# A change to a kernel

A Trainium2 kernel in raw Bass. Each change is traced through the code before it is run; then its result is given, and at the end why.

## The inputs

From the reference program:

~~~python
kernel_name = 'mk_gnn_ffn_d2_gnn_r32_84ba40'
~~~

The reference program's inputs, by name, type and shape:

~~~text
x: float32 [3125, 256]
src: int32 [50000]
dst: int32 [50000]
edge_attr_3: float32 [50000, 3]
edge_weight: float32 [50000]
L0_gnn_weight: float32 [256, 256]
L0_gnn_learnable_diag: float32 [256]
L0_gnn_bias: float32 [256]
L0_ffn_gate_w: float32 [256, 16]
L0_ffn_gate_b: float32 [16]
L0_ffn_w1: float32 [16, 256, 512]
L0_ffn_b1: float32 [16, 512]
L0_ffn_w2: float32 [16, 512, 256]
L0_ffn_b2: float32 [16, 256]
L0_ffn_gamma: float32 [256]
L0_ffn_beta: float32 [256]
L1_gnn_W: float32 [256, 256]
L1_gnn_a_src: float32 [8, 32]
L1_gnn_a_dst: float32 [8, 32]
L1_gnn_edge_W: float32 [256, 3]
L1_gnn_edge_b: float32 [256]
L1_gnn_bias: float32 [256]
L1_ffn_W1: float32 [256, 1024]
L1_ffn_b1: float32 [1024]
L1_ffn_Wg: float32 [1024, 8]
L1_ffn_bg: float32 [8]
L1_ffn_Wd: float32 [8, 1024, 256]
L1_ffn_bd: float32 [8, 256]
~~~

## The kernel

This version passes the check below. Parts that the changes do not touch are left out, as marked.

~~~python
import concourse.bass as bass
from concourse import mybir
from concourse.alu_op_type import AluOpType as ALU
from contextlib import ExitStack, contextmanager
F32 = mybir.dt.float32
I32 = mybir.dt.int32
BF16 = mybir.dt.bfloat16
ACT = mybir.ActivationFunctionType
AX = mybir.AxisListType.X
P = 128
N = 3125
C = 256
KC = C // P
# ... lines 14 to 16 left out
EP, EJ = 125, 400
EW = EP // 16 * 16
G = 4
GE = G * P
NG = (E + NT * (GE - 1)) // GE
UE, GU, UQ = 2 * P, 2, G // 2
NU = (E + NT * (UE - 1)) // UE
NUG = (NU + GU - 1) // GU
assert NU == NUG * GU
H, D = 8, 32
# ... lines 27 to 34 left out
BG = 4
NB = (NUG + BG - 1) // BG
BC, BU = BG * G, BG * GU
# ... lines 38 to 40 left out
class Chain:
    def __init__(self, eng, sem):
        self.eng, self.sem, self.base, self.n = eng, sem, 0, 0
# ... lines 44 to 47 left out
    def turn(self, i, per):
# ... lines 49 to 54 left out
class Pool_:
# ... lines 56 to 61 left out
    def sem(self, name):
        sem = self.nc.alloc_semaphore(f"{self.tag}_{name}")
        self.ctx.callback(spent.append, sem)
        return sem
# ... lines 66 to 70 left out
def bc(ap, at, n):
    shape = list(ap.shape)
    ap = ap.unsqueeze(at)
    return ap.broadcast_to(shape[:at] + [n] + shape[at:])
# ... lines 75 to 112 left out
def window_columns(link, V, cst, w, size, window, wide):
# ... lines 114 to 122 left out
    link(V.tensor_scalar(wide[:, 0, :], cst["ones"][:], at[:, 0:1], None, ALU.mult))
    return V.tensor_scalar(wide[:, 1, :], cst["ones"][:], start[:, 0:1], None, ALU.mult)
# ... lines 125 to 128 left out
def plan_edges(nc, a, A, cst, ek, rec1, tab1, mtab, mask, seen, buckets, starts, gbs, ewz, x, s_x, mean, scale, unsorted, dump):
    K = NT
    count, before = a.sb("count", [P, 2, K]), a.sb("before", [P, K])
    src, dst, nxt = (a.sb(m, [P, EJ], I32) for m in ("src", "dst", "nxt"))
# ... lines 133 to 136 left out
    wide = [a.sb(f"wide{k}", [P, 2, P]) for k in range(3)]
# ... lines 138 to 146 left out
    s_edge, s_over, s_act, s_std, s_wide, s_row, s_seen = (
        a.sem(m) for m in ("edge", "over", "act", "std", "wide", "row", "seen"))
    s_wn, s_bias, s_turned, s_enc, s_zero, s_split, s_out = (
        a.sem(m) for m in ("wn", "bias", "turned", "enc", "zero", "split", "out"))
    s_src, s_dst, s_in, s_next, s_falls, s_fell, s_clear, s_keys, s_of, s_pos, s_none = (
        a.sem(m) for m in ("src", "dst", "in", "next", "falls", "fell", "clear", "keys", "of", "pos", "none"))
    full = (NT - 1) * P
    with nc.Block() as block:
        @block.scalar
        def _(act):
# ... lines 157 to 160 left out
            act.wait_ge(s_src, 16)
            nc.scalar.copy(rec1[:EP, :, 0], src[:EP]).then_inc(s_of, 1)
# ... lines 163 to 184 left out
            nc.scalar.activation(scale[:], square[:], ACT.Sqrt, bias=eps[:, 0:1], scale=1.0 / C).then_inc(s_std, 1)
# ... lines 186 to 204 left out
        def _(dve):
            link, V = Chain(dve, s_chain), nc.vector
            of = [ek[k][:EP] for k in range(2)]
            dve.wait_ge(s_src, 16)
            link(V.tensor_scalar(part[:EP], src[:EP], 7, None, ALU.arith_shift_right))
# ... lines 210 to 248 left out
            window_columns(link, V, cst, w, GE, cst["ip"][:, 0:1], wide[0]).then_inc(s_wide, 1)
            dve.wait_ge(s_sums, 2)
            dve.wait_ge(s_wide, 1)
            window_ends(link, V, total_ps[1], w, UE)
            window_columns(link, V, cst, w, UE, cst["ip"][:, 0:1], wide[1]).then_inc(s_wide, 1)
            dve.wait_ge(s_wide, 2)
            window_columns(link, V, cst, w, UE, later[:, 0:1], wide[2]).then_inc(s_wide, 1)
# ... lines 256 to 262 left out
            link(V.reciprocal(scale[:], scale[:]))
        @block.tensor
        def _(pe):
# ... lines 266 to 282 left out
            for k, (to, at, rows) in enumerate(((0, 0, NG), (1, 0, P), (1, P, NU - P))):
                pe.wait_ge(s_wide, k + 1)
                for m in range(2):
                    last = nc.tensor.transpose(row_ps[to][:, m * 2 * P + at:m * 2 * P + at + rows], wide[k][0:rows, m, :],
# ... lines 287 to 289 left out
        def _(sp):
            last = (EP - 1) * EJ
            sp.dma_start(src[:EP], A["src"].rearrange("(p j) -> p j", p=EP)).then_inc(s_src, 16)
# ... lines 293 to 322 left out
def order_edges(nc, a, cst, rec, table, mask, seen, unsorted):
# ... lines 324 to 327 left out
    before, count, total, base = (a.sb(m, [P, NT]) for m in ("before", "count", "total", "base"))
# ... lines 329 to 334 left out
    with nc.Block() as block:
        @block.vector
        def _(dve):
            with guarded(dve, only_if):
                link, V = Chain(dve, s_chain), nc.vector
                for d, (shift, K) in enumerate(digits):
# ... lines 341 to 347 left out
                    link(V.tensor_tensor(m, bc(digit[:EP], 1, K), bc(cst["iota"][:EP, 0:K], 2, EJ), ALU.is_equal))
# ... lines 349 to 361 left out
                    link(V.tensor_tensor(s, s, bc(base[:EP, 0:K], 2, EJ), ALU.add))
# ... lines 363 to 404 left out
def message_rows(nc, a, A, cst, n, tab1, starts, buckets, gbs, dump, mtab, etab, segtab, ix1, penn, wts, s_w1, s_wts,
                 x, mean, scale, agg):
    H8 = H
# ... lines 408 to 418 left out
    fields, left = [a.sb(f"fields{s}", [P, BC, PF], BF16) for s in range(2)], a.sb("left", [P, BC, 3])
    rcb = [a.sb(f"rcb{s}", [P, BC, 32], BF16) for s in range(2)]
    prep = a.sb("prep", [P, BC, H8], BF16)
# ... lines 422 to 427 left out
    p_cnt, p_line = p_end[:, P:P + BC], p_end[:, 2 * P:2 * P + P // 2].bitcast(BF16)
    (s_chain, s_ix, s_hot, s_turned, s_hott, s_eth, s_mm, s_rw, s_id, s_go, s_fields, s_rcb, s_rct, s_place, s_prep,
     s_line, s_seg, s_back, s_isend, s_cnt, s_penn, s_clear, s_lines) = (a.sem(m) for m in (
         "chain", "ix", "hot", "turned", "hott", "eth", "mm", "rw", "id", "go", "fields", "rcb", "rct", "place", "prep",
         "line", "seg", "back", "isend", "cnt", "penn", "clear", "lines"))
    s_shift, s_n, s_agg, s_here, s_sum, s_took, s_bias, s_blank = (
        a.sem(m) for m in ("shift", "n", "agg", "here", "sum", "took", "bias", "blank"))
# ... lines 435 to 450 left out
    with nc.Block() as block:
        @block.sync
        def _(sp):
# ... lines 454 to 488 left out
            store_seg(NB - 1)
# ... lines 490 to 496 left out
            for k in range(2):
                sp.wait_ge(s_segst[k], 16 * ((NB - k + 1) // 2))
        @block.vector
        def _(dve):
            link, V = Chain(dve, s_chain), nc.vector
            def records(t):
# ... lines 503 to 508 left out
                V.tensor_tensor(of_unit, of_unit, bc(nbucket[:, gs[0] * GU:(gs[-1] + 1) * GU], 2, UQ),
# ... lines 510 to 533 left out
            def hots(g):
# ... lines 535 to 537 left out
                V.tensor_tensor(et[g % ES][:, 0:G * P].rearrange("p (q d) -> p q d", q=G), bc(cst["iota"][:], 1, G),
                                bc(rows[:, g % SR, :, 1], 2, P), ALU.is_equal).then_inc(s_hot, 1)
            def messages(g):
# ... lines 541 to 543 left out
                V.tensor_tensor(rw[g % RS][:, :, 0:C], p_m[g % 2][:], bc(rows[:, g % SR, :, 6], 2, C), ALU.mult).then_inc(s_rw, 1)
# ... lines 545 to 553 left out
            def counts(t):
                w = len(groups(t)) * G
                dve.wait_ge(s_cnt, t + 1)
                V.tensor_scalar(penn[:, t * BC:t * BC + w], p_cnt[:, 0:w], -1.0, BIG, ALU.add, ALU.mult).then_inc(s_penn, 1)
            def own_rows():
                V.tensor_tensor(shift[:], mean[:], scale[:], ALU.mult).then_inc(s_shift, 1)
                for i in range(OWN):
                    V.tensor_scalar(n[:, i, :], x[:, i, :], mean[:, i:i + 1], scale[:, i:i + 1], ALU.add, ALU.mult).then_inc(s_n, 1)
            def homes(g):
# ... lines 563 to 566 left out
                V.tensor_tensor(hott[g % 2][:], bc(cst["iota"][:], 1, G), bc(low[:, g % 2], 2, P),
# ... lines 568 to 608 left out
        def _(pe):
            T = nc.tensor
            def turn(g):
# ... lines 612 to 665 left out
            for g in range(AHEAD):
                turn(g)
            pe.wait_ge(s_n, NT)
            for g in range(NUG):
                t = g // BG
                products(g)
                if g + AHEAD < NUG:
                    turn(g + AHEAD)
# ... lines 674 to 682 left out
        def _(act):
# ... lines 684 to 692 left out
            def replicate(t):
# ... lines 694 to 699 left out
                S.copy(prep[:, 0:w, :], bc(flat(t)[:, :, 1], 2, H8)).then_inc(s_prep, 1)
# ... lines 701 to 703 left out
                S.copy(rcb[t % 2][:, 0:w, 0:3 * PF].rearrange("p c (i f) -> p c i f", f=PF),
                       bc(fields[t % 2][:, 0:w, :], 2, 3)).then_inc(s_rcb, 1)
# ... lines 706 to 726 left out
            for i in range(OWN, NT):
                S.activation(n[:, i, :], x[:, i, :], ACT.Identity, bias=shift[:, i:i + 1],
                             scale=scale[:, i:i + 1]).then_inc(s_n, 1)
# ... lines 730 to 743 left out
        def _(pool):
# ... lines 745 to 749 left out
            for g in range(NUG):
# ... lines 751 to 753 left out
                pool.sem_inc(s_go, 1)
# ... lines 755 to 761 left out
HW = H * (D + 1)
HR = C + H
HN = C + H
HP = C + 2 * H
# ... lines 766 to 779 left out
class Norm:
# ... lines 781 to 803 left out
    def scale(self, dve, link, V, c):
# ... lines 805 to 809 left out
def nodes0(nc, a, cst, wts, s_wts, x, n, agg, ntab, logits):
    two = range(2)
    xs, xt = [a.sb(f"xs{s}", [P, C]) for s in two], [a.sb(f"xt{s}", [P, C]) for s in two]
    nn, xg = [a.sb(f"nn{s}", [P, TB, C]) for s in two], [a.sb(f"xg{s}", [P, C]) for s in two]
    p_t, p_o, p_g = ([a.ps(f"{m}{s}", [P, 512]) for s in two] for m in ("p_t", "p_o", "p_g"))
# ... lines 815 to 818 left out
    s_store = [a.sem(f"store{s}") for s in two]
    AHEAD, BEHIND = 2, 8
    with nc.Block() as block:
        @block.sync
        def _(sp):
# ... lines 824 to 827 left out
            for k in two:
                sp.wait_ge(s_store[k], 16 * ((TURNS - k + 1) // 2))
        @block.vector
        def _(dve):
# ... lines 832 to 842 left out
            def normalized(c):
                norm.scale(dve, link, V, c)
# ... lines 845 to 849 left out
            def take(c):
                dve.wait_ge(s_l, (c + 1) * TB)
                V.tensor_tensor(logits[:, c * TB:(c + 1) * TB, :], p_l[:, 0:TB * E0].rearrange("p (t e) -> p t e", e=E0),
                                bc(wts["bg"][:], 1, TB), ALU.add).then_inc(s_took, 1)
# ... lines 854 to 870 left out
        def _(pe):
            T = nc.tensor
            def turn(i):
# ... lines 874 to 906 left out
            turn(0)
            for i in range(NT + BEHIND):
                if i + 1 < NT:
                    turn(i + 1)
# ... lines 911 to 939 left out
def gate(nc, tag, cst, logits, K, keys, weights):
    ranks = len(weights)
    with ExitStack() as ctx:
# ... lines 943 to 946 left out
        with nc.Block() as block:
            @block.vector
            def _(dve):
                link, V = Chain(dve, s_chain), nc.vector
                link(V.tensor_scalar(rev[:], cst["iota"][:, 0:K], -1.0, float(K), ALU.mult, ALU.add))
                for r in range(ranks):
                    key = keys[:, r * NT:(r + 1) * NT]
                    link(V.tensor_reduce(top[r][:], logits[:], AX, ALU.max))
                    link(V.tensor_tensor(eq[:], logits[:], bc(top[r][:], 2, K), ALU.is_equal))
                    link(V.tensor_tensor(eq[:], eq[:], bc(rev[:], 1, NT), ALU.mult))
                    link(V.tensor_reduce(key, eq[:], AX, ALU.max))
                    link(V.tensor_scalar(key, key, -1.0, float(K), ALU.mult, ALU.add))
                    if r < ranks - 1:
                        link(V.tensor_tensor(eq[:], bc(cst["iota"][:, 0:K], 1, NT), bc(key, 2, K), ALU.is_equal))
# ... lines 961 to 967 left out
                else:
                    V.tensor_tensor(logits[:], logits[:], bc(top[0][:], 2, K), ALU.subtract).then_inc(s_arg, 1)
# ... lines 970 to 973 left out
            def _(act):
                act.wait_ge(s_arg, 1)
                to = top[1] if ranks == 2 else logits
                nc.scalar.activation(to[:], to[:], ACT.Exp).then_inc(s_exp, 1)
def route(nc, a, cst, keys, ranks, K, S, experts, gather_at, scatter_at, first_load=None):
# ... lines 979 to 982 left out
    before, count, groups, ends, base = (a.sb(m, [P, K]) for m in ("before", "count", "groups", "ends", "base"))
# ... lines 984 to 993 left out
    with nc.Block() as block:
# ... lines 995 to 1005 left out
        def _(dve):
            link, V = Chain(dve, s_chain), nc.vector
            link(V.tensor_tensor(mask[:], bc(keys[:], 1, K), bc(cst["iota"][:, 0:K], 2, J), ALU.is_equal))
# ... lines 1009 to 1022 left out
            link(V.tensor_tensor(seen, seen, bc(base[:], 2, J), ALU.add))
# ... lines 1024 to 1031 left out
            for i in range(PARTS):
# ... lines 1033 to 1035 left out
                link(V.tensor_tensor(to[:, :, 0, :], bc(cst["iota"][:, 0:S], 1, JP), bc(slot[:, js], 2, S), ALU.is_equal))
                link(V.tensor_tensor(to[:, :, 1, :], to[:, :, 0, :], bc(column[:, js], 2, S), ALU.mult))
                link(V.tensor_scalar(to[:, :, 2, :], to[:, :, 0, :], cst["ip"][:, 0:1], None, ALU.mult))
                V.tensor_tensor(hot[i % 2][:], bc(cst["iota"][:], 1, JP), bc(lane[:, js], 2, P), ALU.is_equal).then_inc(s_hot, 1)
            link(V.tensor_tensor(cmp, bc(cst["iota"][0:1, 0:S], 2, K), bc(ends[0:1], 1, S), ALU.is_ge))
# ... lines 1041 to 1063 left out
def run_experts(nc, a, cst, tiles, count, experts, gather_at, scatter_at, rows_table, w1, b1t, FC, w2, b2, func, ytable,
                ready, extra):
    RS = 3
    two, slots = range(2), range(RS)
    HB = (FC * P + 511) // 512
    rows, ys = [a.sb(f"rows{s}", [P, C]) for s in slots], [a.sb(f"ys{s}", [P, C]) for s in slots]
    xt, ht = [a.sb(f"xt{s}", [P, C]) for s in two], [a.sb(f"ht{s}", [P, FC, P]) for s in two]
    turned, y = [a.ps(f"turned{s}", [P, 512]) for s in two], [a.ps(f"y{s}", [P, 512]) for s in two]
    hidden = [a.ps(f"hidden{s}", [P, HB * 512]) for s in two]
    s_turned, s_xt, s_hidden, s_ht, s_y, s_ys, s_go, s_own1, s_bias, s_own2 = (
        a.sem(m) for m in ("turned", "xt", "hidden", "ht", "y", "ys", "go", "own1", "bias", "own2"))
    s_rows, s_out = ([a.sem(f"{m}{s}") for s in slots] for m in ("rows", "out"))
    own1, own2 = a.sb("own1", [P, KC, FC * P]), a.sb("own2", [P, FC, C])
    bias = [a.sb(f"bias{s}", [P, FC]) for s in two]
    s_extra = a.sem("extra")
    with nc.Block() as block:
        @block.gpsimd
        def _(pool):
            def gather(t):
                if t >= RS:
                    pool.wait_ge(s_turned, t - RS + 1)
                    pool.sem_inc(s_go, 1)
# ... lines 1086 to 1088 left out
            def scatter(t):
                pool.wait_ge(s_ys, t + 1)
                pool.sem_inc(s_go, 1)
# ... lines 1092 to 1143 left out
        def _(pe):
            T = nc.tensor
            def turn(t):
# ... lines 1147 to 1172 left out
            turn(0)
            turn(1)
            first_products(0)
            for t in range(tiles):
                if t + 1 < tiles:
                    first_products(t + 1)
                if t + 2 < tiles:
                    turn(t + 2)
# ... lines 1181 to 1204 left out
def last_experts(nc, a, cst, tiles, experts, gather_at, scatter_at, table, w2, b2, out, s_w2, s_old):
    RS, YS = 6, 3
    two = range(2)
    half = FC1 // 2
    rows, ys = [a.sb(f"rows{s}", [P, HT]) for s in range(RS)], [a.sb(f"ys{s}", [P, C]) for s in range(YS)]
    ht, own2, part = [a.sb(f"ht{s}", [P, FC1, P]) for s in two], [a.sb(f"own2{s}", [P, FC1, C]) for s in two], a.sb("part", [P, C])
    turned, y = [a.ps(f"turned{s}", [P, FC1, P]) for s in two], [a.ps(f"y{s}", [P, 512]) for s in two]
    s_turned, s_ht, s_y, s_ys, s_go, s_own2, s_part = (a.sem(m) for m in ("turned", "ht", "y", "ys", "go", "own2", "part"))
    s_rows, s_out = ([a.sem(f"{m}{s}") for s in range(k)] for m, k in (("rows", RS), ("out", YS)))
    with nc.Block() as block:
        @block.gpsimd
        def _(pool):
            def gather(t):
                if t >= RS:
                    pool.wait_ge(s_ys, t - RS + 1)
                    pool.sem_inc(s_go, 1)
# ... lines 1221 to 1223 left out
            def scatter(t):
                pool.wait_ge(s_ys, t + 1)
                pool.sem_inc(s_go, 1)
# ... lines 1227 to 1273 left out
        def _(pe):
            T = nc.tensor
            def turn(t):
# ... lines 1277 to 1293 left out
            turn(0)
            for t in range(tiles):
                if t + 1 < tiles:
                    turn(t + 1)
                products(t)
        @block.scalar
        def _(act):
            S = nc.scalar
            def copy_rows(t):
                for k in two:
# ... lines 1304 to 1310 left out
def nodes1(nc, a, cst, A, wts, s_wts, x, n_table, ytable, wt, hparts, hdram, acc):
    two = range(2)
    got = [[a.sb(f"got{r}{c}", [P, TB, C])[:] for c in range(TURNS)] for r in two]
    got.append([acc[:, c * TB:(c + 1) * TB, 0:C] for c in range(TURNS)])
    n2 = [a.sb(f"n2{s}", [P, TB, C]) for s in two]
    w, av, minus = a.sb("w", [P, KC, HP]), a.sb("av", [P, 2, C]), a.sb("minus", [P, P], BF16)
    tmp, none = a.sb("tmp", [P, KC, C]), a.sb("none", [P, HR])
    xt = [a.sb(f"xt{s}", [P, C]) for s in two]
# ... lines 1319 to 1323 left out
    (s_av, s_chain, s_none, s_pw, s_w, s_wa, s_shift, s_n, s_t, s_xt, s_o, s_row, s_first, s_less, s_second, s_left,
     s_third, s_zero, s_clear, s_minus) = (a.sem(m) for m in (
         "av", "chain", "none", "pw", "w", "wa", "shift", "n", "t", "xt", "o", "row", "first", "less", "second", "left",
         "third", "zero", "clear", "minus"))
    s_got, s_out = [a.sem(f"got{c}") for c in range(TURNS)], [a.sem(f"out{s}") for s in range(4)]
    with nc.Block() as block:
        @block.sync
        def _(sp):
# ... lines 1332 to 1335 left out
            def store(i):
                sp.wait_ge(s_row, i + 1)
                sp.dma_start(hdram[i * P:(i + 1) * P], row[i % 4][:, H:HP]).then_inc(s_out[i % 4], 16)
# ... lines 1339 to 1350 left out
        def _(dve):
# ... lines 1352 to 1361 left out
            def update(c):
                norm.scale(dve, link, V, c)
# ... lines 1364 to 1370 left out
            def offsets(c):
                again.scale(dve, link, V, c)
# ... lines 1373 to 1376 left out
            V.tensor_scalar(minus[:], cst["ident"][:], -1.0, None, ALU.mult).then_inc(s_minus, 1)
            dve.wait_ge(s_av, 32)
            dve.wait_ge(s_w, 1)
            for k, to in ((0, w[:, :, H + C:HP]), (1, w[:, :, 0:H])):
                link(V.tensor_tensor(tmp[:], w[:, :, H:H + C], bc(av[:, k, :], 1, KC), ALU.mult))
                link(V.tensor_reduce(to, tmp[:].rearrange("p k (h d) -> p k h d", d=D), AX, ALU.add))
# ... lines 1383 to 1392 left out
        def _(pe):
            T = nc.tensor
            def turn(i):
# ... lines 1396 to 1410 left out
            def less_first(i):
# ... lines 1412 to 1415 left out
                T.matmul(p_less[i % 2][:, 0:HN], minus[:], hparts[:, i, 0, :], start=False, stop=True).then_inc(s_less, 1)
            def less_second(i):
# ... lines 1418 to 1421 left out
                T.matmul(p_left[0][:, 0:HN], minus[:], hparts[:, i, 0, :], start=False, stop=False)
                T.matmul(p_left[0][:, 0:HN], minus[:], hparts[:, i, 1, :], start=False, stop=True).then_inc(s_left, 1)
# ... lines 1424 to 1428 left out
            pe.wait_ge(s_minus, 1)
            turn(0)
            for i in range(NT + 2):
                if i % TB < TB - 1 and i + 1 < NT:
                    turn(i + 1)
# ... lines 1434 to 1439 left out
                if i % TB == TB - 1 and i + 1 < NT:
                    turn(i + 1)
        @block.scalar
        def _(act):
            S = nc.scalar
            def apply(i):
# ... lines 1446 to 1450 left out
                S.activation(n2[c % 2][:, b, :], x[:, i, :], ACT.Identity, bias=again.mean[:, i:i + 1],
                             scale=again.t0[:, i:i + 1]).then_inc(s_n, 1)
# ... lines 1453 to 1470 left out
            def clear(i):
                S.copy(acc[:, i, :], none[:]).then_inc(s_clear, 1)
            act.wait_ge(s_pw, 1)
            S.copy(w[:, :, H:H + C], p_w[:]).then_inc(s_w, 1)
# ... lines 1475 to 1535 left out
def hidden1(nc, a, cst, A, x, acc, front):
    w2, b2b, logits, s_w2, table = (front[m] for m in ("w2", "b2b", "logits", "s_w2", "table"))
    two = range(2)
    RS, half = 3, FC1 // 2
    w1, b1t = a.sb("w1", [P, KC, F1]), a.sb("b1t", [P, FC1])
    n, hr = [a.sb(f"n{s}", [P, CT, C]) for s in two], [a.sb(f"hr{s}", [P, CT, half * P]) for s in range(RS)]
    den, part = a.sb("den", [P, NT, H]), [a.sb(f"part{s}", [P, C]) for s in two]
    flat, wg, bg = a.sb("flat", [FC1, P]), a.sb("wg", [P, FC1, E1]), a.sb("bg", [P, E1])
    bi = a.sb("bi", [P, C])
    xt, ht = [a.sb(f"xt{s}", [P, KC, CT * P]) for s in two], [a.sb(f"ht{s}", [P, CT * P]) for s in two]
    flip = [a.sb(f"flip{s}", [E1, CT * P]) for s in two]
    p_t, p_h, p_r = ([a.ps(f"{m}{s}", [P, 512]) for s in two] for m in ("p_t", "p_h", "p_r"))
# ... lines 1548 to 1552 left out
    s_kept = [a.sem(f"kept{s}") for s in range(RS)]
    def tiles(c):
        return range(c * CT, min(c * CT + CT, NT))
    def wide(c):
        return len(tiles(c)) * P
    with nc.Block() as block:
        @block.sync
        def _(sp):
# ... lines 1561 to 1573 left out
            def store_units(m):
                lo, hi, at = tiles(m // 2)[0], tiles(m // 2)[-1] + 1, m % 2 * half * P
                sp.wait_ge(s_hr, (m + 1) * half)
                sp.dma_start(table[lo * P:hi * P, at:at + half * P].rearrange("(t p) f -> p t f", p=P),
                             hr[m % RS][:, 0:hi - lo, :]).then_inc(s_kept[m % RS], 16)
# ... lines 1579 to 1586 left out
            for k in range(RS):
                sp.wait_ge(s_kept[k], 16 * ((2 * CTURNS - k + RS - 1) // RS))
        @block.vector
        def _(dve):
            link, V = Chain(dve, s_chain), nc.vector
            sums = acc[:].rearrange("p t (h d) -> p t h d", d=D + 1)
            def node(i):
                to = part[i % 2]
                link(V.tensor_tensor(to[:].rearrange("p (h d) -> p h d", d=D), sums[:, i, :, 0:D],
                                     bc(den[:, i, :], 2, D), ALU.mult))
# ... lines 1597 to 1599 left out
            def normalized(c):
                norm.scale(dve, link, V, c)
# ... lines 1602 to 1605 left out
            def units_back(j):
                c, m, f = j // FC1, j // half, j % half
                dve.wait_ge(s_back, j + 1)
                if f == 0 and m >= RS:
                    dve.wait_ge(s_kept[m % RS], 16 * (m // RS))
                V.tensor_copy(hr[m % RS][:, 0:len(tiles(c)), f * P:(f + 1) * P],
                              p_r[j % 2][:, 0:wide(c)].rearrange("p (t m) -> p t m", m=P)).then_inc(s_hr, 1)
            link(V.tensor_scalar(den[:], sums[:, :, :, D], 1e-10, None, ALU.max))
            link(V.reciprocal(den[:], den[:]))
            dve.wait_ge(s_bi, 16)
            for c in two:
# ... lines 1617 to 1632 left out
            link(V.tensor_tensor(logits[:], p_l[:, 0:NT * E1].rearrange("p (t e) -> p t e", e=E1), bc(bg[:], 1, NT), ALU.add))
        @block.tensor
        def _(pe):
            T = nc.tensor
            def turn(i):
# ... lines 1638 to 1644 left out
            def hidden(j):
# ... lines 1646 to 1649 left out
                for k in range(KC):
                    last = T.matmul(p_h[j % 2][:, 0:wide(c)], w1[:, k, f * P:(f + 1) * P], xt[c % 2][:, k, 0:wide(c)],
# ... lines 1652 to 1661 left out
            def gates(j):
# ... lines 1663 to 1666 left out
                T.matmul(p_g[0:E1, 0:wide(c)], wg[:, f, :], ht[j % 2][:, 0:wide(c)], start=(f == 0),
# ... lines 1668 to 1676 left out
            for i in tiles(0):
                turn(i)
            for j in range(CTURNS * FC1):
                c, f = j // FC1, j % FC1
                hidden(j)
                if c + 1 < CTURNS and f >= 3 and f - 3 < len(tiles(c + 1)):
                    turn(tiles(c + 1)[f - 3])
                if j:
                    turn_units(j - 1)
                    gates(j - 1)
                if c and f == 2:
                    back(c - 1)
            turn_units(CTURNS * FC1 - 1)
            gates(CTURNS * FC1 - 1)
            back(CTURNS - 1)
        @block.scalar
        def _(act):
            S = nc.scalar
            def copy_turned(i):
                c, b = i // CT, i % CT
                act.wait_ge(s_t, i + 1)
                if c >= 2 and b == 0:
                    act.wait_ge(s_h, (c - 1) * FC1)
                S.copy(xt[c % 2][:, :, b * P:(b + 1) * P], p_t[i % 2][:, 0:C].rearrange("p (k m) -> p k m", k=KC)).then_inc(s_xt, 1)
            def units(j):
                c, f = j // FC1, j % FC1
                act.wait_ge(s_h, j + 1)
                if j >= 2:
                    act.wait_ge(s_back, j - 1)
                    act.wait_ge(s_g, j - 1)
                S.activation(ht[j % 2][:, 0:wide(c)], p_h[j % 2][:, 0:wide(c)], ACT.Gelu, bias=b1t[:, f:f + 1]).then_inc(s_ht, 1)
            def flips(c):
                act.wait_ge(s_g, (c + 1) * FC1)
                if c >= 2:
                    act.wait_ge(s_l, c - 1)
                S.copy(flip[c % 2][:, 0:wide(c)], p_g[0:E1, 0:wide(c)]).then_inc(s_flip, 1)
            act.wait_ge(s_b1, 1)
            S.copy(b1t[:], p_l[:, 0:FC1]).then_inc(s_bt, 1)
            act.wait_ge(s_bt, 1)
            norm.root(act, S, 0)
            norm.root(act, S, 1)
            for i in tiles(0):
                copy_turned(i)
            for j in range(CTURNS * FC1):
                c, f = j // FC1, j % FC1
                units(j)
                if c and f == 0:
                    flips(c - 1)
                if f == CT + 2 and c + 2 < CTURNS:
                    norm.root(act, S, c + 2)
                if c + 1 < CTURNS and f >= 3 and f - 3 < len(tiles(c + 1)):
                    copy_turned(tiles(c + 1)[f - 3])
            flips(CTURNS - 1)
def split(link, V, parts, rest, src):
    link(V.tensor_copy(parts[0], src))
    link(V.tensor_tensor(rest, src, parts[0], ALU.subtract))
    link(V.tensor_copy(parts[1], rest))
    link(V.tensor_tensor(rest, rest, parts[1], ALU.subtract))
    link(V.tensor_copy(parts[2], rest))
def attention(nc, a, cst, etab, segtab, ewz, ix1, penn, gb, keep, hparts, hdram, acc, spare):
    RS, SE, TS = 12, 10, 4
    two = range(2)
    LAG = 7
    BK = BU + 1
    ids, turns = a.sb("ids", [P, NB * BU + 1]), [a.sb(f"turns{s}", [P, H * BK + 1], BF16) for s in two]
    minus = a.sb("minus", [P, P])
    tops, ahead = (a.sb(m, [P, H, BK], BF16) for m in ("tops", "ahead"))
    hz = [a.sb(f"hz{s}", [P, ET], BF16) for s in range(SE)]
    seg = [a.sb(f"seg{s}", [P, 2, P], BF16) for s in two]
    hot = [a.sb(f"hot{s}", [P, G, P]) for s in two]
    rows = a.sb("rows", [P, RS, G, HR])
    enc = [a.sb(f"enc{s}", [P, G, C]) for s in two]
    al = [a.sb(f"al{s}", [P, BC, H]) for s in two]
    run, back = a.sb("run", [P, P]), a.sb("back", [P, P], BF16)
    ntop = [a.sb(f"ntop{s}", [P, H, BK], BF16) for s in two]
    fall = [a.sb(f"fall{s}", [P, H]) for s in two]
    total = [a.sb(f"total{s}", [P, HW])[:] for s in two] + [lent[:, 0:HW] for lent in spare]
    ex = [a.sb(f"ex{s}", [P, BC, H]) for s in two]
    msg = [a.sb(f"msg{s}", [P, G, HW]) for s in two]
    p_h = a.ps("p_h", [P, G, C])
    p_z = a.ps("p_z", [P, G, C])
# ... lines 1758 to 1768 stand in the diff
    def hot_of(g, q):
        return hz[g % SE][:, q * P:(q + 1) * P]
    def hott_of(g, q):
        return hz[g % SE][:, (G + q) * P:(G + q + 1) * P]
    with nc.Block() as block:
        @block.sync
        def _(sp):
            for g in range(NUG):
                t = g // BG
                if g % BG == 0:
                    w = len(groups(t)) * G * H
                    if t >= 2:
                        sp.wait_ge(s_rb, t - 1)
                    sp.dma_start(seg[t % 2][0:w], segtab[t, 0:w]).then_inc(s_seg[t % 2], 16)
                if g >= SE:
                    sp.wait_ge(s_wide, g - SE + 1)
                    sp.wait_ge(s_edge, (g - SE) // BG + 1)
                sp.dma_start(hz[g % SE][:], etab[g]).then_inc(s_hz[g % SE], 16)
        @block.gpsimd
        def _(pool):
            for g in range(NUG):
                if g >= RS:
                    pool.wait_ge(s_msg, g - RS + 1)
                for q in range(G):
                    nc.gpsimd.indirect_dma_start(
                        rows[:, g % RS, q, :], None, hdram,
                        bass.IndirectOffsetOnAxis(ap=ix1[:, g, q:q + 1], axis=0)).then_inc(s_rows[g % RS], 16)
        @block.tensor
        def _(pe):
            T = nc.tensor
            own = {}
            def own_tiles(g):
                own[g] = []
                for u in range(g * GU, (g + 1) * GU):
                    b = pe.value_load(gb[0:1, u:u + 1], min_val=0, max_val=NT - 1)
                    own[g].append(hparts[:, bass.ds(b, 1), :, :].rearrange("p a k c -> p (a k) c"))
            def encoders(g):
                pe.wait_ge(s_hz[g % SE], 16 * (g // SE + 1))
                if g:
                    pe.wait_ge(s_enc, g)
                for i in range(G // 2):
                    last = T.matmul(p_z[:, 2 * i:2 * i + 2, :], hz[g % SE][:, 2 * G * P:ET], ewz[:, 2 * i:2 * i + 2, :],
                                    start=True, stop=True)
                last.then_inc(s_z, 1)
            def destinations(g):
                if g:
                    pe.wait_ge(s_prod, g)
                for q in range(G):
                    for k in range(3):
                        last = T.matmul(p_h[:, q, :], hott_of(g, q), own[g][q // UQ][:, k, H:HN], start=(k == 0), stop=(k == 2))
                last.then_inc(s_h, 1)
# ... lines 1820 to 1825 stand in the diff
                        last = T.matmul(p_adst[:, c * H:(c + 1) * H], hott_of(g, q), own[g][q // UQ][:, k, 0:H],
                                        start=(g % BG == 0 and q == 0 and k == 0), stop=False)
                last.then_inc(s_adst, 1)
            def sources(t):
                gs = groups(t)
                w, at = len(gs) * G, slice(gs[0] % RS, gs[0] % RS + len(gs))
                for g in gs:
                    pe.wait_ge(s_rows[g % RS], 16 * G * (g // RS + 1))
                T.matmul(p_adst[:, 0:w * H].rearrange("p (c h) -> p c h", h=H), cst["ident"][:],
                         rows[:, at, :, C:HR].rearrange("p g q h -> p (g q) h"), start=False, stop=True).then_inc(s_src, 1)
            def line(t):
# ... lines 1837 to 1843 stand in the diff
                w = len(groups(t)) * G * H
                pe.wait_ge(s_rb, t + 1)
                T.transpose(p_back[:, 0:w], run[0:w, :], cst["ident"][0:w, 0:w]).then_inc(s_back, 1)
            def tops(t):
                pe.wait_ge(s_backc, t + 1)
                w = len(groups(t)) * G
                T.matmul(a_top[:, 0:w * H].rearrange("p (c h) -> p c h", h=H), cst["identb"][:],
                         bc(penn[:, t * BC:t * BC + w], 2, H), start=True, stop=False)
                for g in groups(t):
                    for q in range(G):
                        c = g % BG * G + q
                        last = T.matmul(a_top[:, c * H:(c + 1) * H], hot_of(g, q), back[:, c * H:(c + 1) * H],
                                        start=False, stop=(c + 1 == w))
                last.then_inc(s_top, 1)
            def edge_tops(t):
                w = len(groups(t)) * G * H
                pe.wait_ge(s_minus, 1)
                pe.wait_ge(s_new, t + 1)
                T.matmul(a_edge[:, 0:w], minus[:], al[t % 2][:].rearrange("p c h -> p (c h)")[:, 0:w], start=True, stop=False)
                for g in groups(t):
                    for q in range(G):
                        c = g % BG * G + q
                        last = T.matmul(a_edge[:, c * H:(c + 1) * H], hott_of(g, q), ntop[t % 2][:, :, g % BG * GU + q // UQ + 1],
                                        start=False, stop=((c + 1) * H == w))
                last.then_inc(s_edge, 1)
            def sums(g):
                pe.wait_ge(s_msg, g + 1)
                pe.wait_ge(s_wide, g + 1)
                pe.wait_ge(s_weight, g + 1)
                for u in range(g * GU, (g + 1) * GU):
                    if u >= 2:
                        pe.wait_ge(s_add, u - 1)
                    for r in range(UQ):
                        q = u % GU * UQ + r
                        last = T.matmul(p_acc[u % 2][:, 0:HW], hot[g % 2][:, q, :], msg[g % 2][:, q, :],
                                        start=(r == 0), stop=(r == UQ - 1))
                    last.then_inc(s_acc, 1)
            own_tiles(0)
            encoders(0)
            destinations(0)
            for s in range(NUG + LAG + 3):
                t, j = s // BG, s % BG
                if j == 0 and 0 < t <= NB:
                    line(t - 1)
                if j == 1 and 0 < t <= NB:
                    tops(t - 1)
                if s < NUG:
                    offsets(s)
                    if j == BG - 1 or s == NUG - 1:
                        sources(t)
                if s + 1 < NUG:
                    own_tiles(s + 1)
                    encoders(s + 1)
                    destinations(s + 1)
                if j == 0 and 0 < t <= NB:
                    turn_back(t - 1)
                if j == 1 and 0 < t <= NB:
                    edge_tops(t - 1)
                if 0 <= s - LAG - 1 < NUG:
                    sums(s - LAG - 1)
        @block.scalar
        def _(act):
            S = nc.scalar
            def encodings(g):
                act.wait_ge(s_z, g + 1)
                if g >= 2:
                    act.wait_ge(s_red, g - 1)
                S.activation(enc[g % 2][:], p_z[:], ACT.Relu).then_inc(s_enc, 1)
# ... lines 1912 to 1918 stand in the diff
                       ex[t % 2][:, j * G:(j + 1) * G, :].unsqueeze(3)).then_inc(s_weight, 1)
            def widen(g):
                act.wait_ge(s_hz[g % SE], 16 * (g // SE + 1))
                if g >= 2:
                    act.wait_ge(s_acc, (g - 1) * GU)
                S.copy(hot[g % 2][:], hz[g % SE][:, 0:G * P].rearrange("p (q d) -> p q d", q=G)).then_inc(s_wide, 1)
            def copy_back(t):
                w = len(groups(t)) * G * H
                act.wait_ge(s_back, t + 1)
                S.copy(back[:, 0:w], p_back[:, 0:w]).then_inc(s_backc, 1)
            def penalties(t):
                if t >= 2:
                    act.wait_ge(s_new, t - 1)
                S.copy(turns[t % 2][:, 0:H * BK].rearrange("p (h k) -> p h k", k=BK)[:, :, 1:BK],
                       bc(ids[:, t * BU:(t + 1) * BU], 1, H)).then_inc(s_turn, 1)
            def falls(t):
                act.wait_ge(s_new, t + 1)
                S.activation(fall[t % 2][:], fall[t % 2][:], ACT.Exp).then_inc(s_fall, 1)
            def keep_totals(g):
                for u in range(g * GU, (g + 1) * GU):
                    b = act.value_load(gb[0:1, u:u + 1], min_val=0, max_val=NT - 1)
                    act.wait_ge(s_add, u + 1)
                    if u:
                        act.wait_ge(s_kept, u)
                    S.copy(acc[:, bass.ds(b, 1), :].rearrange("p a c -> p (a c)"), total[u % TS][:]).then_inc(s_kept, 1)
# ... lines 1944 to 1950 stand in the diff
            for s in range(NUG + LAG + 3):
                t, j = s // BG, s % BG
                if 0 <= s - LAG - 3 < NUG:
                    keep_totals(s - LAG - 3)
                if s + 1 < NUG:
                    encodings(s + 1)
                if j == 0 and 0 < t <= NB:
                    penalties(t - 1)
                    copy_back(t - 1)
                if j == 1 and 0 < t <= NB:
                    falls(t - 1)
                if j == 2 and 0 < t <= NB:
                    exponents(t - 1)
                if 0 <= s - LAG < NUG:
                    weights(s - LAG)
                if 0 < s - LAG < NUG:
                    widen(s - LAG)
            act.wait_ge(s_kept, NU)
        @block.vector
        def _(dve):
            link, V = Chain(dve, s_chain), nc.vector
            def same_windows():
                link(V.memset(ids[:], 1.0))
                link(V.tensor_copy(ids[:, 1:NU + 1], keep[:]))
                link(V.tensor_tensor(keep[:], ids[:, 1:NU + 1], ids[:, 0:NU], ALU.is_equal))
                link(V.memset(ids[:, NU:NB * BU + 1], -2.0 * BIG))
                for s in two:
                    link(V.memset(turns[s][:], -2.0 * BIG))
                V.tensor_scalar(ids[:, 0:NU], keep[:], -1.0, 2.0 * BIG, ALU.add, ALU.mult).then_inc(s_pen, 1)
            def products(g):
                t, j, e = g // BG, g % BG, enc[g % 2]
                dve.wait_ge(s_h, g + 1)
                dve.wait_ge(s_enc, g + 1)
                V.tensor_tensor(e[:], e[:], p_h[:], ALU.mult).then_inc(s_prod, 1)
                dve.wait_ge(s_prod, g + 1)
                V.tensor_reduce(al[t % 2][:, j * G:(j + 1) * G, :].rearrange("p q h -> p (q h)"),
                                e[:].rearrange("p q (h d) -> p (q h) d", h=H), AX, ALU.add).then_inc(s_red, 1)
            def alphas(t):
                gs = groups(t)
                w = len(gs) * G
                to = al[t % 2][:, 0:w]
                dve.wait_ge(s_red, gs[-1] + 1)
                dve.wait_ge(s_src, t + 1)
                link(V.tensor_tensor(to, to, p_adst[:, 0:w * H].rearrange("p (c h) -> p c h", h=H), ALU.add))
                V.scalar_tensor_tensor(to, to, 0.2, to, ALU.mult, ALU.max).then_inc(s_al, 1)
            def segments(t):
                w = len(groups(t)) * G * H
                dve.wait_ge(s_seg[t % 2], 16 * (t // 2 + 1))
                dve.wait_ge(s_line, t + 1)
                link(V.tensor_tensor_scan(run[0:w], seg[t % 2][0:w, 0, :], p_line[0:w, 0:P], 0.0, ALU.add, ALU.max))
                V.tensor_tensor(run[0:w], run[0:w], seg[t % 2][0:w, 1, :], ALU.mult).then_inc(s_rb, 1)
            def maxima(t):
                gs = groups(t)
                n, w = len(gs) * GU, len(gs) * G
                top = ntop[t % 2]
                dve.wait_ge(s_top, t + 1)
                link(V.tensor_reduce(tops[:, :, 1:n + 1].rearrange("p h u -> p u h"),
                                     a_top[:, 0:w * H].rearrange("p (u q h) -> p u h q", q=UQ, h=H), AX, ALU.max))
                dve.wait_ge(s_turn, t + 1)
                link(V.tensor_tensor_scan(ahead[:].rearrange("p h k -> p (h k)"), turns[t % 2][:, 0:H * BK],
                                          tops[:].rearrange("p h k -> p (h k)"), 0.0, ALU.add, ALU.max))
                link(V.tensor_tensor_scan(top[:].rearrange("p h k -> p (h k)")[:, ::-1], turns[t % 2][:, 1:H * BK + 1][:, ::-1],
                                          ahead[:].rearrange("p h k -> p (h k)")[:, ::-1], 0.0, ALU.add, ALU.max))
                link(V.scalar_tensor_tensor(fall[t % 2][:], tops[:, :, 0], turns[t % 2][:, 1:2], top[:, :, 1], ALU.add,
                                            ALU.subtract))
                V.tensor_copy(tops[:, :, 0], top[:, :, n]).then_inc(s_new, 1)
# ... lines 2017 to 2028 stand in the diff
                if u >= TS:
                    dve.wait_ge(s_kept, u - TS + 1)
                if j == 0:
                    dve.wait_ge(s_fall, t + 1)
                    link(V.tensor_tensor(to[:].rearrange("p (h d) -> p h d", d=D + 1),
                                         last[:].rearrange("p (h d) -> p h d", d=D + 1), bc(fall[t % 2][:], 2, D + 1), ALU.mult))
                    dve.wait_ge(s_acc, u + 1)
                    V.tensor_tensor(to[:], to[:], p_acc[u % 2][:, 0:HW], ALU.add).then_inc(s_add, 1)
                else:
                    dve.wait_ge(s_acc, u + 1)
                    V.scalar_tensor_tensor(to[:], last[:], keep[:, u:u + 1], p_acc[u % 2][:, 0:HW], ALU.mult,
                                           ALU.add).then_inc(s_add, 1)
                dve.wait_ge(s_add, u + 1)
            V.tensor_scalar(minus[:], cst["ident"][:], -1.0, None, ALU.mult).then_inc(s_minus, 1)
            same_windows()
            link(V.memset(tops[:], -BIG))
            link(V.memset(total[TS - 1][:], 0.0))
            for s in range(NUG + LAG + 3):
                t, j = s // BG, s % BG
                if s < NUG:
                    products(s)
                if j == 0 and 0 < t <= NB:
                    segments(t - 1)
                if j == 1 and 0 < t <= NB:
                    maxima(t - 1)
                if 0 <= s - LAG - 2 < NUG:
                    for u in range((s - LAG - 2) * GU, (s - LAG - 1) * GU):
                        gathered(u)
                if 0 <= s - LAG < NUG:
                    messages(s - LAG)
                if s < NUG and (j == BG - 1 or s == NUG - 1):
                    alphas(t)
def build(nc, A, out):
    spent.clear()
    with ExitStack() as ctx:
        top = Pool_(nc, ctx, "top")
        cst = {n: top.sb(n, [P, P]) for n in ("iota", "lower", "ident", "ones")}
        cst["identb"], cst["ip"] = top.sb("identb", [P, P], BF16), top.sb("ip", [P, 1])
        with ExitStack() as c1:
            constants(nc, Pool_(nc, c1, "const"), cst)
        gb = [top.sb(f"gb{k}", [33, of], I32) for k, of in enumerate((NG, NU))]
        ix1, penn = top.sb("ix1", [P, NUG, G], I32), top.sb("penn", [P, NUG * G], BF16)
        ewz = top.sb("ewz", [P, G, C], BF16)
        s_x = top.sem("x_in")
        tab1 = nc.dram_tensor("tab1", (E + GE, 8), F32, kind="Internal").ap()
        mtab = nc.dram_tensor("mtab", (DUMP + 3 * BG * GE, RW), F32, kind="Internal").ap()
        ntab = nc.dram_tensor("ntab", (NPAD, C), F32, kind="Internal").ap()
        hdram = nc.dram_tensor("hdram", (NPAD + P, HR), F32, kind="Internal").ap()
        etab = nc.dram_tensor("etab", (NUG, P, ET), BF16, kind="Internal").ap()
        segtab = nc.dram_tensor("segtab", (NB, P, 2, P), BF16, kind="Internal").ap()
        x = top.sb("x", [P, NT, C])
        with ExitStack() as cx:
            b = Pool_(nc, cx, "plan")
            starts = [places[32:33, :] for places in gb]
            buckets = [b.sb(f"bucket{k}", [P, of]) for k, of in enumerate((NG, NU))]
            dump = b.sb("dump", [P, 3 * BG, G])
            mean, scale = b.sb("mean", [P, NT]), b.sb("scale", [P, NT])
            with ExitStack() as c2:
                a = Pool_(nc, c2, "edges")
                ek = [a.sb(f"key{k}", [P, EJ]) for k in range(2)]
                rec1, unsorted = a.sb("rec1", [P, EJ, 8]), a.sb("unsorted", [1, 1], I32)
                mask, seen = a.sb("mask", [P, NT, EJ]), a.sb("seen", [P, NT, EJ])
                with ExitStack() as c3:
                    plan_edges(nc, Pool_(nc, c3, "place"), A, cst, ek, rec1, tab1, mtab, mask, seen, buckets, starts, gb, ewz, x, s_x, mean, scale,
                               unsorted, dump)
                with ExitStack() as c3:
                    order_edges(nc, Pool_(nc, c3, "order"), cst, rec1, tab1, mask, seen, unsorted)
            w = Pool_(nc, cx, "wts")
            wts = {m: w.sb(m, shape) for m, shape in (
                ("b1t", [P, E0, FC0]), ("gabe", [P, 2, C]), ("wn", [P, KC, C]))}
            wts["ga"], wts["be"] = (wts["gabe"][:, r, :] for r in range(2))
            s_w1, s_wts = w.sem("w1"), w.sem("small")
            logits, wt = w.sb("logits", [P, NT, E0]), [w.sb(f"wt{r}", [P, NT]) for r in range(2)]
            with ExitStack() as ce:
                wts["w1"] = Pool_(nc, ce, "first").sb("w1", [P, E0, KC, F0])
                with ExitStack() as cn:
# ... lines 2105 to 2109 left out
                    with ExitStack() as c2:
                        agg = Pool_(nc, c2, "agg").sb("agg", [P, NT, C])
                        with ExitStack() as c3:
                            message_rows(nc, Pool_(nc, c3, "msgs"), A, cst, n, tab1, starts, buckets, gb, dump, mtab,
                                         etab, segtab, ix1, penn, wts, s_w1, s_wts, x, mean, scale, agg)
# ... lines 2115 to 2118 left out
            acc = Pool_(nc, cx, "sum").sb("acc", [P, NT, HW])
            with ExitStack() as c0:
                hparts = Pool_(nc, c0, "heads").sb("parts", [P, NT, 3, HN], BF16)
                with ExitStack() as c1:
                    nodes1(nc, Pool_(nc, c1, "upd1"), cst, A, wts, s_wts, x, ntab, ytab, wt, hparts, hdram, acc)
                with ExitStack() as c1:
                    attention(nc, Pool_(nc, c1, "att"), cst, etab, segtab, ewz, ix1, penn, gb[1], buckets[1], hparts, hdram, acc,
# ... lines 2126 to 2131 left out
            with ExitStack() as c0:
                hidden1(nc, Pool_(nc, c0, "hid1"), cst, A, x, acc, front)
            ffn1(nc, cst, out, front)
_INS = ['x', 'src', 'dst', 'edge_attr_3', 'edge_weight', 'L0_gnn_weight', 'L0_gnn_learnable_diag', 'L0_gnn_bias',
# ... lines 2136 to 2153 left out
~~~

## The check

Each version is built for the chip and then run in the instruction-level simulator with its race detector on. The run must end, and the outputs must be finite and agree with the reference within bounds. A version can fail by a data race, a semaphore race, a deadlock, NaN or inf, wrong values, a read of memory that it has not written, or a refusal by the build. The simulator fills memory that was never written with NaN and refuses most reads of bytes that still belong to an earlier tile.

## Change 1, to the kernel above

~~~diff
--- before.py
+++ after.py
@@ -1758,11 +1758,12 @@
     p_acc = [a.ps(f"p_acc{s}", [P, 512]) for s in two]
     p_adst = a.ps("p_adst", [P, 512])
     p_top = a.ps("p_top", [P, 512])
+    p_ex = [p_adst[:, (s + 1) * BC * H:(s + 2) * BC * H].rearrange("p (c h) -> p c h", h=H) for s in two]
     p_line, p_back, a_top, a_edge = (p_top[:, k * P:(k + 1) * P] for k in range(4))
     (s_z, s_enc, s_h, s_prod, s_red, s_adst, s_al, s_line, s_chain, s_rb, s_back, s_backc, s_top, s_new, s_fall, s_edge,
-     s_src, s_minus, s_pen, s_turn, s_ex, s_msg, s_wide, s_acc, s_add, s_go, s_weight, s_kept) = (a.sem(m) for m in (
+     s_src, s_minus, s_pen, s_turn, s_ex, s_exc, s_msg, s_wide, s_acc, s_add, s_go, s_weight, s_kept) = (a.sem(m) for m in (
          "z", "enc", "h", "prod", "red", "adst", "al", "line", "chain", "rb", "back", "backc", "top", "new", "fall", "edge",
-         "src", "minus", "pen", "turn", "ex", "msg", "wide", "acc", "add", "go", "weight", "kept"))
+         "src", "minus", "pen", "turn", "ex", "exc", "msg", "wide", "acc", "add", "go", "weight", "kept"))
     s_rows, s_hz, s_seg = ([a.sem(f"{m}{s}") for s in range(k)] for m, k in (("rows", RS), ("hz", SE), ("seg", 2)))
     def groups(t):
         return range(t * BG, min(t * BG + BG, NUG))
@@ -1820,6 +1821,10 @@
             def offsets(g):
                 if g >= BG:
                     pe.wait_ge(s_al, g // BG)
+                if g == LAG:
+                    pe.wait_ge(s_ex, 1)
+                if g > LAG:
+                    pe.wait_ge(s_msg, g - LAG)
                 for q in range(G):
                     c = g % BG * G + q
                     for k in range(3):
@@ -1837,7 +1842,7 @@
                 w = len(groups(t)) * G * H
                 pe.wait_ge(s_al, t + 1)
                 if t:
-                    pe.wait_ge(s_ex, t)
+                    pe.wait_ge(s_exc, t)
                 T.transpose(p_line[0:w, 0:P], al[t % 2][:].rearrange("p c h -> p (c h)")[:, 0:w],
                             cst["ident"][:]).then_inc(s_line, 1)
             def turn_back(t):
@@ -1912,7 +1917,7 @@
             def weights(g):
                 t, j = g // BG, g % BG
                 if j == 0:
-                    act.wait_ge(s_ex, t + 1)
+                    act.wait_ge(s_exc, t + 1)
                 if g >= 2:
                     act.wait_ge(s_acc, (g - 1) * GU)
                 S.copy(msg[g % 2][:].rearrange("p q (h d) -> p q h d", d=D + 1)[:, :, :, D:D + 1],
@@ -1944,7 +1949,13 @@
             def exponents(t):
                 w = len(groups(t)) * G
                 act.wait_ge(s_edge, t + 1)
-                S.activation(ex[t % 2][:, 0:w], a_edge[:, 0:w * H].rearrange("p (c h) -> p c h", h=H), ACT.Exp, scale=-1.0).then_inc(s_ex, 1)
+                if t:
+                    act.wait_ge(s_msg, min(t * BG - 1, NUG))
+                if (t + 1) * BG + 3 > NUG:
+                    act.wait_ge(s_al, NB)
+                act.wait_ge(s_adst, min((t + 1) * BG + 3, NUG))
+                S.activation(p_ex[t % 2][:, 0:w], a_edge[:, 0:w * H].rearrange("p (c h) -> p c h", h=H), ACT.Exp, scale=-1.0).then_inc(s_ex, 1)
+                S.activation(ex[t % 2][:, 0:w], a_edge[:, 0:w * H].rearrange("p (c h) -> p c h", h=H), ACT.Exp, scale=-1.0).then_inc(s_exc, 1)
             act.wait_ge(s_pen, 1)
             encodings(0)
             widen(0)
@@ -2017,12 +2028,14 @@
                 dve.wait_ge(s_new, t + 1)
             def messages(g):
                 t, j = g // BG, g % BG
-                dve.wait_ge(s_ex, t + 1)
+                dve.wait_ge(s_ex, min((g + LAG - 2) // BG, NB))
+                dve.wait_ge(s_adst, min(g + LAG + 1, NUG))
+                dve.wait_ge(s_src, (g + LAG + 1) // BG if g + LAG + 1 < NUG else NB)
                 if g >= 2:
                     dve.wait_ge(s_acc, (g - 1) * GU)
                 V.tensor_tensor(msg[g % 2][:].rearrange("p q (h d) -> p q h d", d=D + 1)[:, :, :, 0:D],
                                 rows[:, g % RS, :, 0:C].rearrange("p q (h d) -> p q h d", d=D),
-                                bc(ex[t % 2][:, j * G:(j + 1) * G, :], 3, D), ALU.mult).then_inc(s_msg, 1)
+                                bc(p_ex[t % 2][:, j * G:(j + 1) * G, :], 3, D), ALU.mult).then_inc(s_msg, 1)
             def gathered(u):
                 t, j = u // BU, u % BU
                 last, to = total[(u - 1) % TS], total[u % TS]
~~~

### Trace

1. The hunks, in order.
 - Names: `p_ex[0]` and `p_ex[1]` are views of `p_adst`, and semaphore `s_exc` is added.
 - `offsets(g)` (PE): new waits, `s_ex >= 1` at g == 7 and `s_msg >= g - 7` above that.
 - `line(t)` (PE) and `weights(g)` (ACT): wait on `s_exc` in place of `s_ex`.
 - `exponents(t)` (ACT): waits on `s_msg`, `s_al`, `s_adst`; then two Exp activations of `a_edge`, one to `p_ex` (`s_ex`) and one to `ex` (`s_exc`).
 - `messages(g)` (DVE): waits on `s_ex`, `s_adst`, `s_src`; reads `p_ex` instead of `ex`.

2. Numbers. E = 125·400 = 50000 and NT = 25. NU = (50000 + 25·255)//256 = 220, so NUG = 110 and NB = 28; batch 27 holds only groups 108 and 109. BC·H = 128. `p_adst` is [P, 512] fp32, one 2 KiB bank: columns 0..127 hold the logits, `p_ex[0]` is 128..255 and `p_ex[1]` is 256..383. No overlap and no growth.

3. Legality. ACT writes fp32 to PSUM, a 4-byte dtype. `messages` has one PSUM input (`p_ex`) and one SBUF input (`rows`), and the Trainium skill's PSUM page allows VectorE at most one PSUM tensor input. The broadcast shape [P,4,8,32] matches the `rows` view. Legal.

4. Does the matmul with `start=(g % BG == 0 ...)` destroy `p_ex`? It fires in `offsets(4t+8)`, while `messages(4t+1)` onwards still read `p_ex[t%2]`. The PSUM page says that `first_mm` clears bits over the bank and not data, and that bytes it does not write stay readable. The matmuls write columns 0..127 only, so the values survive. ACT writes do not change bits, so the open logit group is unharmed too.

5. The main question: three engines now use one bank, and that page makes any overlap of two of them a collision. First PE against ACT. `exponents(t)` waits `s_adst >= 4t+7`, so `offsets(4t+6)` is complete, and `sources(t)`, issued after `offsets(4t+3)`, completed before it because matmuls complete in program order. The next PE write is `offsets(4t+7)`. For t = 0 it waits `s_ex >= 1`. For t = 1 it is `offsets(11)`, waiting `s_msg >= 4`, so `messages(3)`, which waited `s_ex >= (3+5)//4 = 2`. Middle trip t = 25: `offsets(107)` waits `s_msg >= 100`, and `messages(99)` waited `s_ex >= 26`. Both sides are ordered.

6. The tail for PE against ACT. t = 26: 27·4+3 = 111 > 110, so `s_al >= 28` is waited; `alphas(27)` itself waited `s_src >= 28`, so every PE write and every logit read is over. t = 27 likewise. t = 25 gives 107, not above 110, and step 5 covers it.

7. ACT against `alphas` (DVE). Up to t = 26 `offsets(4t+4)` waited `s_al >= t+1`, so `alphas(t)` finished before `exponents(t)`; for t = 27 the `s_al >= 28` wait of step 6 gives this. `alphas(t+1)` waits `s_src >= t+2`; `sources(t+1)` follows `offsets(4t+7)`, hence follows the `p_ex` write. Ordered.

8. ACT against `messages`. `exponents(t)` waits `s_msg >= 4t-1`, that is `messages(4t-2)`. Could `messages(4t-1)` run alongside? It waits `s_ex >= (4t+4)//4 = t+1`. Last: t = 27 waits 107 (`messages(106)`), and `messages(107)` waits 112//4 = 28. Data: `messages(4t+j)` waits at least t+1 for j = 0..2 and t+2 (capped at 28) for j = 3, so its slot is written. Reuse of slot t%2 by `exponents(t+2)` waits `messages(4t+6)`. No gap.

9. PE against `messages`. `messages(g)` waits `s_adst >= g+8`, so `offsets(g+7)` is done, and `s_src >= (g+8)//4`. With g+7 = 4T+3 that is T+1, covering `sources(T)`, which directly follows. The next, `offsets(g+8)`, waits `s_msg >= g+1`. From g = 102 the waits are 110 and 28, all of PE's writes. That interval is clean.

10. `p_top` and `ex`. Both activations read `a_edge`; `line(t+1)` waits only the second one's `s_exc >= t+1`. Is the first one's read ordered? `offsets(4t+7)` already brought in `s_ex >= t+1`. In the tail, `line(27)` at s = 112 follows `sums(103)` at s = 111, which waits `s_msg >= 104`, and `messages(103)` waited `s_ex >= 27`. Covered. `ex` is now read only by `weights`, behind `s_exc >= t+1`; before `exponents(t)` rewrites the slot, `weights(4t-2)` waited `s_acc` for `sums(4t-4)`, which waited the older `s_weight`. The removed DVE wait `s_ex >= t+1` is replaced by one never smaller, so the reuse of `al` and `ntop` keeps its ordering.

11. Deadlock, by loop index s. DVE `messages(s-7)` needs `offsets(s)` of PE's trip s, which needs `messages(s-8)` of DVE's trip s-1 and `alphas` of an earlier trip. It also needs `s_ex >= (s-2)//4`; the tightest case s = 4τ+2 needs `exponents(τ-1)`, issued on ACT in the same trip. That needs `edge_tops(τ-1)` from PE trip s-1, `messages(4τ-6)` = `messages(s-8)` from DVE trip s-1, and `offsets(s)`. Nothing there waits on DVE's `messages(s-7)`. ACT's earlier `encodings(s+1)` needs PE's `encoders(s+1)` of trip s, after `offsets(s)`; that one needs only `s_enc >= s+1`.

12. First trips: s = 6, `exponents(0)` needs `s_adst >= 7` (trip 6) and `edge_tops(0)` (trip 5). s = 7, `offsets(7)` needs that `s_ex`, then `sources(1)`, then `messages(0)` with `s_adst >= 8`, `s_src >= 2`. `sources` needs gathers whose slot waits reach only `messages(s-12)`. At s = 109 `messages(102)` gets 110 and 28, then `alphas(27)` runs, which frees `exponents(26)` at s = 110. No cycle. `sums(s-8)` needs `weights(s-8)`, ACT trip s-1, which also holds.

13. Semaphores: `s_ex` and `s_exc` are each raised by ACT alone, with monotone targets up to 28, so each wait has one meeting increment.

14. Forecast: the riskiest new access is ACT's write of `p_ex` into the live logit bank. It is closed by `act.wait_ge(s_adst, ...)` on one side and `pe.wait_ge(s_msg, g - LAG)` on the other, with `messages` holding `s_ex`. No fault was found, so a pass is expected; what doubt remains concerns lines left out.

Verdict before the run: it passes the check (chance of passing: 88 in 100).

### Result

The version passed the check. It also gave the right result on a Trainium2 chip.

## Why change 1 passed

A near version failed with a data race:

~~~text
PsumBankConflict: PSUM bank conflict (core 0): Activation WRITE(att_p_adst) and the earlier DVE READ(att_p_adst) both use PSUM bank 6, partitions 0-31, and nothing orders them: the earlier instruction is DVE instruction #2863 and engine Activation is only synchronized with DVE instructions through #2862.
Prior Instruction I-53623 : DVE TensorTensor wait:S[att_src]>=28 out=[dt.float32@att_al1_set:[[128, 128], [1, 64]]] in=[dt.float32@att_al1_set:[[128, 128], [1, 64]], dt.float32@att_p_adst_set:[[512, 128], [1, 64]]] op=AluOpType.add  update:S[att_chain]++1
[cut]
~~~

From that version to this one:

~~~diff
--- before.py
+++ after.py
@@ -1952,4 +1952,6 @@
                 if t:
                     act.wait_ge(s_msg, min(t * BG - 1, NUG))
+                if (t + 1) * BG + 3 > NUG:
+                    act.wait_ge(s_al, NB)
                 act.wait_ge(s_adst, min((t + 1) * BG + 3, NUG))
                 S.activation(p_ex[t % 2][:, 0:w], a_edge[:, 0:w * H].rearrange("p (c h) -> p c h", h=H), ACT.Exp, scale=-1.0).then_inc(s_ex, 1)
~~~

The weak point is the tail, where ACT writes `p_ex` into the bank that `alphas` (DVE) still reads. `exponents(t)` writes there, and `alphas(t+1)` must fall wholly before or after it. In middle trips `alphas(t+1)` needs `sources(t+1)`, which follows `offsets(4t+7)`; that waits `s_msg >= 4t`, and `messages(4t-1)` waited `s_ex >= t+1`, so the write comes first.

For t = 26 there is no `offsets(111)`. The other waits of `exponents(26)` are `s_edge >= 27`, `s_msg >= 103` and `s_adst >= 110`; they cover `edge_tops(26)`, `messages(102)` and `offsets(109)`. At s = 109 DVE issues `messages(102)` and then `alphas(27)`, so the add of `alphas(27)` is left open. `act.wait_ge(s_al, NB)` closes it, with `sources(27)`, which `alphas(27)` awaited.

The near version lacks that line. Its message names a DVE TensorTensor waiting `att_src >= 28`, with 64 columns of `al1`: `alphas(27)`, two groups times 4 times 8. ACT is synchronized through #2862, likely `messages(102)`, and the reader is #2863. The ACT writer is not printed in full; it is likely `exponents(26)`.

The rule is in the message and the PSUM page: two engines may not use one bank and quadrant unordered, even at disjoint columns.

The trace in hindsight. The forecast was right. Step 6 decided it: it gave 27·4+3 = 111 > 110, tied `s_al >= 28` to `alphas(27)`, and noted that this wait brings `s_src >= 28` with it. That is the pair of the near version's message.

Step 11 has one false phrase: `encoders(s+1)` "needs only `s_enc >= s+1`". It also waits `pe.wait_ge(s_hz[g % SE], 16 * (g // SE + 1))`. That load waits for `s_wide >= s-8` and an `s_edge` of an earlier batch, so no cycle follows.

Step 7 states its second order for every t, but it holds only up to t = 25: at t = 26 there is no `offsets(111)`, so `alphas(27)` does not follow the `p_ex` write, and only the `s_al` wait of step 6 orders the pair, the other way round.

Step 14 credits the `s_adst` and `s_msg` waits and leaves out the `s_al` line that the near version shows to be decisive.

The pass settles for the simulator the doubts about deadlock and bank order; the chip gave the right result.

To carry over. When one engine starts writing into a PSUM bank that others use in a software pipeline, recheck the order at the last batches, where the later iteration whose wait gave the order no longer exists and clamped counts stop covering the other engine's final read.
